# A change to a kernel

A Trainium2 kernel in raw Bass. Each change is traced through the code before it is run; then its result is given, and at the end why.

## The inputs

From the reference program:

~~~python
kernel_name = 'mk_seq_postln_d2_jaxref_r8_61a16f'
~~~

The reference program's inputs, by name, type and shape:

~~~text
L0_attn_hidden_states: float32 [4, 1024, 128]
L0_attn_Wq: float32 [128, 128]
L0_attn_Wk: float32 [128, 128]
L0_attn_Wv: float32 [128, 128]
L0_attn_conv_q: float32 [128, 4]
L0_attn_conv_k: float32 [128, 4]
L0_attn_conv_v: float32 [128, 4]
L0_attn_Wb: float32 [4, 128]
L0_attn_Wmix: float32 [4, 128]
L0_attn_norm_w: float32 [32]
L0_attn_Wo: float32 [128, 128]
L0_ffn_router_w: float32 [8, 128]
L0_ffn_w1: float32 [8, 256, 128]
L0_ffn_w2: float32 [8, 128, 256]
L1_attn_a_param: float32 [128]
L1_attn_w_in: float32 [8, 16, 16]
L1_attn_w_a: float32 [8, 16, 16]
L1_ffn_w1_w: float32 [512, 128]
L1_ffn_w1_s: float32 [512]
L1_ffn_w2_w: float32 [512, 128]
L1_ffn_w2_s: float32 [512]
L1_ffn_h1_w: float32 [512, 512]
L1_ffn_h1_s: float32 [512]
L1_ffn_h2_w: float32 [512, 512]
L1_ffn_h2_s: float32 [512]
L1_ffn_w3_w: float32 [128, 512]
L1_ffn_w3_s: float32 [128]
~~~

## The kernel

This version passes the check below. Parts that the changes do not touch are left out, as marked.

~~~python
from contextlib import ExitStack
import numpy as np
import concourse.bass as bass
import concourse.mybir as mybir
from concourse.alu_op_type import AluOpType as ALU
F32 = mybir.dt.float32
F32R = mybir.dt.float32r
U32 = mybir.dt.uint32
ACT = mybir.ActivationFunctionType
AX = mybir.AxisListType
B, L, D = 4, 1024, 128
NH, DK, C = 4, 32, 32
TOK = 128
NT = L // TOK
W = B * TOK
CN = TOK // C
CT = B * CN
NC = NT * CT
TAPS = 4
HALO = TAPS - 1
# ... lines 21 to 28 left out
SK, SQ, SV, SATT, SKT, SVT = range(6)
NPACK = 6
C_ID, C_MEAN, C_HEAD, C_CAUSAL, C_EYE, C_SEL = 0, 128, 256, 384, 416, 448
# ... lines 32 to 34 left out
def build(nc, io):
    ctx = ExitStack()
    with ctx:
        top = [(nc.sbuf_base + 63) // 64 * 64]
# ... lines 39 to 43 left out
        def over(name, shape, dt, at):
            return nc.alloc_sbuf_tensor_at(name, shape, dt, offset=at)
# ... lines 46 to 57 left out
        head_w = cst[:, C_HEAD:C_HEAD + 128]
# ... lines 59 to 64 left out
        lg = sb("lg", [128, B, E]); mx = sb("mx", [128, B, 8]); mi = sb("mi", [128, B, 8], U32)
        mf = sb("mf", [128, B, 2]); gw = sb("gw", [128, B, 2]); gt2 = sb("gt2", [128, B, 2, E])
        gate = sb("gate", [128, B, E]); iota = sb("iota", [128, E])
        hst = sb("hst", [128, B])
        spv = sb("spv", [128, 12])
        gtT = sb("gtT", [64, W], F32R)
        x1 = sb("x1", [128, W]); x1h = sb("x1h", [128, W], F32R); x1l = sb("x1l", [128, W], F32R)
        x2 = sb("x2", [128, W])
        x3 = sb("x3", [128, W]); x3h = sb("x3h", [128, W], F32R); x3l = sb("x3l", [128, W], F32R)
        acc = sb("acc", [128, W])
        gb = sb("gb", [128, 2, W]); yg = sb("yg", [128, 2, W]); hf = sb("hf", [128, 2, W])
        a1, a2, a3, a4, a5, oT = (sb(n, [128, W]) for n in ("a1", "a2", "a3", "a4", "a5", "oT"))
        temps = top[0]
        m1, m2, m3, m4 = (sb(n, [128, W]) for n in ("m1", "m2", "m3", "m4"))
        f1, f2, f3 = (sb(n, [128, W]) for n in ("f1", "f2", "f3"))
        pk = sb("pk", [128, CT, NPACK, C])
        xt = sb("xt", [128, B, TOK + HALO])
# ... lines 82 to 87 stand in the diff
        qpc = sb("qpc", [128, B, 2, C])
        ws = sb("ws", [128, WCH])
        at_fa = top[0]
        fah = sb("fah", [128, FC, W], F32R); fal = sb("fal", [128, FC, W], F32R)
        at_fb = top[0]
        fbh = sb("fbh", [128, FC, W], F32R); fbl = sb("fbl", [128, FC, W], F32R)
        at_wm = top[0]
        wmh = sb("wmh", [128, WM], F32R); wml = sb("wml", [128, WM], F32R)
        wfh = sb("wfh", [128, WF], F32R); wfl = sb("wfl", [128, WF], F32R)
        assert top[0] <= nc.sbuf_usable_end, top[0]
        wqkv = over("wqkv", [128, 3, 128], F32, temps)
        conv = over("conv", [128, 3, TAPS, 128], F32, temps + 2048)
        tmpv = over("tmpv", [128, 768], F32, temps)
        tmpg = over("tmpg", [128, 256], F32, temps + 4096)
        wtap = over("wtap", [128, 3, TAPS, 128], F32, at_wm)
        wtaph = over("wtaph", [128, 3, TAPS, 128], F32R, at_fa)
        wtapl = over("wtapl", [128, 3, TAPS, 128], F32R, at_fa + 6144)
        stg = over("stg", [128, WM], F32, at_fa)
        kkc = over("kkc", [128, NC, C], F32, at_fb)
        big = over("big", [128, 2, 4096], F32, at_wm)
        apm = big[:, 0, :].rearrange("p (j h i) -> p j h i", j=C, h=NH)
# ... lines 109 to 115 stand in the diff
            wtap_f wtap_hi wtap_done xt_hi xt_ready
            beta_proj qkv_proj qkv_act sq_done ss_done rs_ln rs_act kq_done qn_done kv_tok kexp_done gram_done
            bt_ready beta_tmp beta_tok_done gram_read v_done
            kkt_done kkt_read tinit tv_mul tv_step tg_mul tg_step tt_done tt_read s_zero sp_step
            texp_ready m2_done wu_ready m4_done qp_step os_done s_ready o_copied
            mixl_done mix_act mix_o o_ready osq_done oss_done ors_done og_done wo_done x1_hi
# ... lines 122 to 126 left out
        S = {n: sem(n) for n in names}
        for n in "1234":
            for k in ("y", "mu", "d", "sq", "var", "rs", "x"):
                S[k + n] = sem(f"ln{n}_{k}")
        START = """beta_proj qkv_proj qkv_act sq_done ss_done rs_ln rs_act kq_done qn_done gram_done bt_ready beta_tmp
            gram_read v_done kexp_done ws_lo m2_done wu_ready qp_step os_done s_ready o_copied x1 y2 y4
# ... lines 133 to 140 stand in the diff
            shape = list(ap.shape)
            shape[axis] = n
            return ap.broadcast_to(shape)
        def heads(n):
            return rep(cst[:, C_HEAD:C_HEAD + 128].rearrange("p (o h c) -> p o h c", o=1, h=NH), 1, n)
        def f32(ap):
            return ap.bitcast(F32)
        def by_seq(ap):
            return ap.rearrange("p (b n) -> p b n", b=B)
# ... lines 150 to 155 stand in the diff
            dense(0, 1, None)
            tails(None, 0, 1, None)
            dense(1, 2, None)
            tails(0, 1, 2, None)
            dense(2, 3, 0)
            with eng.Fori(2, NT - 2) as t:
                tails(t - 1, t, t + 1, t - 2)
                dense(t + 1, t + 2, t - 1)
            tails(NT - 3, NT - 2, NT - 1, NT - 4)
            dense(NT - 1, None, NT - 3)
            tails(NT - 2, NT - 1, None, NT - 3)
            dense(None, None, NT - 2)
            tails(NT - 1, None, None, NT - 2)
            dense(None, None, NT - 1)
            tails(None, None, None, NT - 1)
        @block.sync
        def _(sp):
            def load_x(t):
                sp.dma_start(xt[:, :, :], io["xh"][:, bass.ds(t * B, B), :]).then_inc(S["x_in"], 16)
            def load_tile(t):
                sp.wait_ge(*after("y1", t))
                load_x(t)
                sp.wait_ge(*after("o_ready", t))
                sp.dma_start(pk[:, :, 1:, :], io["pack"][:, bass.ds(t * CT, CT), :, :]).then_inc(S["pk_loaded"], 16)
                sp.dma_start(tb[:, :, :, :].rearrange("p b n c -> p (b n) c"),
                             io["tt"][:, bass.ds(t * CT, CT), :]).then_inc(S["tb_in"], 16)
            def store_out(t):
                sp.wait_ge(*after("x4", t + 1))
                sp.dma_start(io["out"][:, bass.ds(t * W, W)], f1[:, :]).then_inc(S["out_stored"], 16)
            sp.dma_start(cst[:, :], io["cst"]).then_inc(S["cst_in"], 16)
            sp.dma_start(wqkv[:, :, :], io["wqkv"]).then_inc(S["conv_in"], 16)
            sp.dma_start(conv[:, :, :, :], io["conv"]).then_inc(S["conv_in"], 16)
            sp.dma_start(vec[:, :], io["vec"]).then_inc(S["w_in"], 16)
            sp.dma_start(wsm[:, :, :], io["wsm"]).then_inc(S["w_in"], 16)
# ... lines 190 to 203 stand in the diff
            sp.dma_start(io["tt"], kkc[:, :, :]).then_inc(S["tt_stored"], 16)
            sp.wait_ge(S["tt_stored"], 16)
            sp.wait_ge(*after("pk_stored", 16 * NT))
            def dense(m, a, f):
                pass
            def tails(f, m, a, l):
                if a is not None and (not isinstance(a, int) or a < NT - 1):
# ... lines 211 to 214 left out
            schedule(sp, dense, tails)
            sp.wait_ge(*after("out_stored", 16 * NT))
        @block.tensor
        def _(pe):
            def mm(out, lhsT, rhs, start=True, stop=True, skip=False):
                return P.matmul(out, lhsT, rhs, start=start, stop=stop, skip_group_check=skip)
            def mm3(out, wh, wl, xh, xl, start=True, stop=True):
                mm(out, wh, xl, start=start, stop=False)
                mm(out, wl, xh, start=False, stop=False)
# ... lines 224 to 230 stand in the diff
                pe.wait_ge(S["xt_ready"], t + 1)
                for m in range(3):
# ... lines 233 to 263 stand in the diff
                    pe.wait_ge(S["kkt_read"], g - 1)
                for j in range(4):
                    i = P.transpose(bank[g % 2][:, j * 128:(j + 1) * 128], kkc[:, :, 4 * g + j], ident)
                i.then_inc(S["kkt_done"], 1)
            pe.wait_ge(S["tv_step"], C - 1)
            pe.wait_ge(S["tg_step"], C - 1)
# ... lines 270 to 280 left out
            pe.wait_ge(*after("ws_lo", NT))
            def mean_product(n, t, src, bk):
                pe.wait_ge(*after("y" + n, t + 1))
                mm(bank[bk][:, :], mean_w, src[:, :]).then_inc(S["mu" + n], 1)
            def var_product(n, t, src, bk):
                pe.wait_ge(S["sq" + n], t + 1)
                mm(bank[bk][:, :], mean_w, src[:, :]).then_inc(S["var" + n], 1)
# ... lines 288 to 322 left out
            def gate_rows(t, e):
                pe.wait_ge(*after("gt_ready", t + 1))
                pe.wait_ge(*after("gb_ready", E * t + e))
                mm(bank[7][:, :], sel[0:40, e:e + 1].broadcast_to([40, 128]), gtT[0:40, :]).then_inc(S["gbp_done"], 1)
# ... lines 327 to 336 left out
            def dense(m, a, f):
# ... lines 338 to 341 left out
                for e in range(E):
# ... lines 343 to 346 left out
                        gate_rows(m, e)
                    if e == 0 and f is not None:
                        output_product(f)
                    if a is not None:
                        (delta_state if e % 2 else delta_attn)(a, e // 2)
# ... lines 352 to 358 stand in the diff
                    if m is not None and e:
                        down(m, e - 1)
                    if a is not None and e % 2 and e < E - 1:
                        delta_wu(a, e // 2 + 1)
                    if f is not None and e == E - 1:
                        if a is not None:
                            pe.wait_ge(*after("mix_act", a + 1))
                        var_product("4", f, f2, 3)
# ... lines 367 to 382 left out
            def hidden(f, o, base, xh, xl, ready, done):
# ... lines 384 to 393 left out
            def tails(f, m, a, l):
# ... lines 395 to 406 left out
                if a is not None:
                    pe.wait_ge(S["osq_done"], a + 1)
                    pe.wait_ge(*after("o_copied", CN * a + CN))
                    mm(bank[2][:, :], head_w, a2[:, :]).then_inc(S["oss_done"], 1)
# ... lines 411 to 420 left out
                if a is not None:
# ... lines 422 to 424 left out
                    mm(bank[3][:, :], wsm[:, 2, :], a3[:, :]).then_inc(S["wo_done"], 1)
                if m is not None:
                    pe.wait_ge(S["x2"], m + 1)
                    mm(bank[0][:, :], wsm[:, 3, :], x2[:, :]).then_inc(S["lru_proj"], 1)
                    mm(bank[1][:, :], wsm[:, 4, :], x2[:, :]).then_inc(S["lru_proj"], 1)
# ... lines 430 to 438 left out
                if a is not None:
                    pe.wait_ge(*after("x1", a + 1))
                    for b in range(B):
                        i = mm(bank[2][:, b * E:(b + 1) * E], x1[:, b * TOK:(b + 1) * TOK], wr[:, :])
# ... lines 443 to 448 left out
                if a is not None:
                    pe.wait_ge(S["gate_ready"], a + 1)
                    for b in range(B):
                        i = mm(bank[3][0:E, b * TOK:(b + 1) * TOK], gate[:, b, :], ident)
# ... lines 453 to 462 left out
        def _(act):
            eps = vec[:, V_EPS:V_EPS + 1]
            l2e = vec[:, V_L2E:V_L2E + 1]
            act.wait_ge(S["w_in"], 32)
            act.wait_ge(S["sp_step"], 1)
# ... lines 468 to 495 stand in the diff
                             ACT.Copy).then_inc(S["kkt_read"], 1)
            act.wait_ge(S["wm_in"], 16)
            act.wait_ge(S["tt_done"], 8)
            for g in range(2):
                c = slice(g * WM // 2, (g + 1) * WM // 2)
                A.activation(wmh[:, c], stg[:, c], ACT.Copy).then_inc(S["wm_hi"], 1)
            def square(n, t, src, dst):
                act.wait_ge(*after("d" + n, t + 1) if n in "134" else (S["d" + n], t + 1))
                A.activation(dst[:, :], src[:, :], ACT.Square).then_inc(S["sq" + n], 1)
            def rstd_ln(n, t, bk, dst):
                act.wait_ge(S["var" + n], t + 1)
                A.activation(dst[:, :], bank[bk][:, :], ACT.Ln, bias=eps).then_inc(S["rs" + n], 1)
            def rstd_exp(n, t, dst):
                act.wait_ge(*after("rs" + n, 2 * t + 1) if n in "34" else (S["rs" + n], 2 * t + 1))
                A.activation(dst[:, :], dst[:, :], ACT.Exp, scale=-0.5).then_inc(S["rs" + n], 1)
            def dense(m, a, f):
                for e in range(E):
                    if m is not None:
# ... lines 514 to 519 left out
                        A.activation(hf[:, 0, :], bank[4][:, :], ACT.Gelu).then_inc(S["gelu_done"], 1)
                        act.wait_ge(*after("dn_done", E * m + max(e - 1, 0)))
                        A.activation(fbh[:, s, :], bank[4][:, :], ACT.Gelu).then_inc(S["gelu_done"], 1)
# ... lines 523 to 526 left out
                        A.activation(hf[:, 1, :], bank[5][:, :], ACT.Gelu).then_inc(S["gelu_done"], 1)
                        act.wait_ge(S["gbp_done"], k + 1)
                        act.wait_ge(*after("yg_ready", E * m + max(e - 1, 0)))
                        A.activation(gb[:, e % 2, :], bank[7][:, :], ACT.Copy).then_inc(S["gb_ready"], 1)
                    if a is not None and e == 5:
                        act.wait_ge(S["mixl_done"], a + 1)
                        act.wait_ge(*after("x1", a))
                        A.activation(a4[:, :], bank[3][:, :], ACT.Tanh, scale=0.5).then_inc(S["mix_act"], 1)
                    if f is not None and e == 3:
                        square("4", f, f1, f2)
            def silu(f, c):
                act.wait_ge(S["g_done"], FC * f + c + 1)
                act.wait_ge(*after("glu_f", FC * f + max(c - 1, 0)))
                A.activation(gb[:, c % 2, :], bank[4 + 2 * (c % 2)][:, :], ACT.Silu,
                             scale=vec[:, V_S1 + c:V_S1 + c + 1]).then_inc(S["g_act"], 1)
            def gelu(f, o, done, acted, v, free, n):
                act.wait_ge(S[done], FC * f + o + 1 + (1 if done in START else 0))
# ... lines 544 to 556 left out
            def tails(f, m, a, l):
                F_, M_, A_, L_ = f is not None, m is not None, a is not None, l is not None
                if F_:
                    act.wait_ge(*after("yg_ready", E * (f + 2 if M_ else NT)))
                    silu(f, 0)
                if A_:
                    act.wait_ge(*after("o_ready", a + 1))
                    A.activation(a2[:, :], a1[:, :], ACT.Square).then_inc(S["osq_done"], 1)
# ... lines 565 to 571 left out
                if A_:
                    act.wait_ge(S["oss_done"], a + 1)
                    A.activation(a5[:, :], bank[2][:, :], ACT.Ln, scale=1.0 / DK, bias=eps).then_inc(S["ors_done"], 1)
# ... lines 575 to 578 left out
                if A_:
                    act.wait_ge(S["ors_done"], 2 * a + 1)
                    A.activation(a5[:, :], a5[:, :], ACT.Exp, scale=-0.5).then_inc(S["ors_done"], 1)
# ... lines 582 to 588 left out
                if M_:
                    act.wait_ge(S["x2"], m + 1)
                    act.wait_ge(S["lru_proj"], 2 * m + 1)
                    A.activation(m1[:, :], bank[0][:, :], ACT.Tanh, scale=0.5).then_inc(S["lru_t"], 1)
                    act.wait_ge(S["lru_proj"], 2 * m + 2)
                    A.activation(m2[:, :], bank[1][:, :], ACT.Tanh, scale=0.5).then_inc(S["lru_t"], 1)
# ... lines 595 to 598 left out
                if M_:
# ... lines 600 to 605 left out
                    A.activation(m4[:, :], m4[:, :], ACT.Ln, scale=-1.0).then_inc(S["lru_l"], 1)
                    act.wait_ge(S["lru_l"], m + 1)
                    A.activation(m4[:, :], m4[:, :], ACT.Exp, scale=0.5).then_inc(S["lru_mult"], 1)
                if A_:
                    rstd_ln("1", a, 3, a4)
                    rstd_exp("1", a, a4)
# ... lines 612 to 619 left out
                if A_:
                    act.wait_ge(S["tk3"], a + 1)
                    A.activation(gw[:, :, 0], gw[:, :, 1], ACT.Tanh, scale=0.5).then_inc(S["th_done"], 1)
                if F_:
                    gelu2(f, 2)
                    gelu2(f, 3)
                if M_:
                    A.preload_act_table_set(LN_EXP)
                    rstd_ln("3", m, 1, m3)
                    rstd_exp("3", m, m3)
# ... lines 630 to 637 stand in the diff
                            conv[:, :, :, :], ALU.mult).then_inc(S["wtap_f"], 1)
# ... lines 639 to 653 stand in the diff
                n, k = C - 1 - j, j + 1
                a = rep(apm[:, j, 3:4, j + 1:C].rearrange("p h (i o) -> p h i o", o=1), 3, k)
                r = rep(tpm[:, 3:4, j:j + 1, 0:k], 2, n)
                m = tmpg[:, 0:n * k].rearrange("p (h i k) -> p h i k", h=1, i=n)
                if j:
                    pool.wait_ge(S["tg_step"], j)
                G.tensor_tensor(m, a, r, ALU.mult).then_inc(S["tg_mul"], 1)
                pool.wait_ge(S["tg_mul"], j + 1)
                o = tpm[:, 3:4, j + 1:C, 0:k]
                G.tensor_tensor(o, o, m, ALU.subtract).then_inc(S["tg_step"], 1)
            pool.wait_ge(S["wm_hi"], 1)
            G.tensor_tensor(wml[:, 0:WM // 2], stg[:, 0:WM // 2], f32(wmh[:, 0:WM // 2]), ALU.subtract)\
                .then_inc(S["wm_lo"], 1)
            pool.wait_ge(S["tt_stored"], 16)
            def t_spread(a, n):
                pool.wait_ge(S["tb_in"], 16 * a + 16)
                pool.wait_ge(*after("m2_done", CN * a + max(n - 1, 0)))
                G.tensor_tensor(texp[:, n % 2, :, :, :], rep(tb[:, :, n:n + 1, :], 2, NH), heads(B), ALU.mult)\
# ... lines 672 to 711 left out
        def _(dve):
            tt, ts, stt = V.tensor_tensor, V.tensor_scalar, V.scalar_tensor_tensor
            dve.wait_ge(S["cst_in"], 16)
            V.tensor_copy(sel[0:40, :], cst[0:40, C_SEL:C_SEL + E])
            V.memset(f32(gtT[:, :]), 0.0)
            V.memset(sexp[:, :, :, :], 0.0)
            V.memset(hst[:, :], 0.0).then_inc(S["s_zero"], 1)
# ... lines 719 to 726 left out
            stt(col(0), ap, -1.0, ap, ALU.mult, ALU.max).then_inc(S["sp_step"], 1)
# ... lines 728 to 730 left out
            sp_op(V.reciprocal(col(3), col(2)))
            sp_op(tt(col(4), col(1), col(3), ALU.mult))
            sp_op(tt(col(5), col(4), col(4), ALU.mult))
            sp_op(ts(col(6), col(5), 1.0 / 17, 1.0 / 15, ALU.mult, ALU.add))
            for k in (13, 11, 9, 7, 5, 3, 1):
                sp_op(tt(col(7), col(6), col(5), ALU.mult))
                sp_op(ts(col(6), col(7), 1.0 / k, None, ALU.add))
            sp_op(tt(col(7), col(6), col(4), ALU.mult))
            sp_op(ts(col(8), ap, 0.0, None, ALU.max))
# ... lines 740 to 783 stand in the diff
            for h in range(NH):
                i = V.memset(big[:, 1, h * C:C * NH * C:NH * C + 1], 1.0)
            i.then_inc(S["tinit"], 1)
            dve.wait_ge(S["kkt_read"], 8)
            dve.wait_ge(S["tinit"], 2)
            for j in range(C - 1):
                n, k = C - 1 - j, j + 1
                a = rep(apm[:, j, 0:3, j + 1:C].rearrange("p h (i o) -> p h i o", o=1), 3, k)
                r = rep(tpm[:, 0:3, j:j + 1, 0:k], 2, n)
# ... lines 793 to 795 left out
                tt(m, a, r, ALU.mult).then_inc(S["tv_mul"], 1)
                dve.wait_ge(S["tv_mul"], j + 1)
                o = tpm[:, 0:3, j + 1:C, 0:k]
                tt(o, o, m, ALU.subtract).then_inc(S["tv_step"], 1)
            for g in range(8):
                dve.wait_ge(S["tt_done"], g + 1)
                tt(kkc[:, :, 4 * g:4 * g + 4].rearrange("p c i -> p i c"),
                   bank[g % 2][:, :].rearrange("p (i c) -> p i c", i=4),
                   rep(beta_tok[:, :].rearrange("p (o c) -> p o c", o=1), 1, 4), ALU.mult).then_inc(S["tt_read"], 1)
            dve.wait_ge(S["wm_hi"], 2)
            tt(wml[:, WM // 2:], stg[:, WM // 2:], f32(wmh[:, WM // 2:]), ALU.subtract).then_inc(S["wm_lo"], 1)
            dve.wait_ge(S["tt_stored"], 16)
            def centre(n, t, buf, bk):
                dve.wait_ge(S["mu" + n], t + 1)
                tt(buf[:, :], buf[:, :], bank[bk][:, :], ALU.subtract).then_inc(S["d" + n], 1)
            def scale(n, t, buf, rs, out):
                dve.wait_ge(*after("rs" + n, 2 * t + 2) if n in "34" else (S["rs" + n], 2 * t + 2))
                return tt(out[:, :], buf[:, :], rs[:, :], ALU.mult)
            def delta_spread(t, n):
# ... lines 815 to 817 left out
                tt(spread[:, :, :, :], rep(bank[0][:, 0:256].rearrange("p (s o c) -> p s o c", s=8, o=1), 2, NH),
                   heads(8), ALU.mult).then_inc(S["wu_ready"], 1)
            def delta_qp(t, n):
                k = CN * t + n
                dve.wait_ge(S["m4_done"], k + 1)
                bk = bank[1][:, 0:256].rearrange("p (b s c) -> p b s c", b=B, s=2)
                tt(qpc[:, :, 0, :], pk[:, n:CT:CN, SQ, :], bk[:, :, 0, :], ALU.subtract).then_inc(S["qp_step"], 1)
                tt(qpc[:, :, 1, :], rep(eye.rearrange("p (o c) -> p o c", o=1), 1, B), bk[:, :, 1, :],
                   ALU.subtract).then_inc(S["qp_step"], 1)
# ... lines 827 to 835 left out
            def gated(m, e):
# ... lines 837 to 840 left out
                tt(yg[:, e % 2, :], bank[6][:, :], gb[:, e % 2, :], ALU.mult).then_inc(S["yg_ready"], 1)
            def dense(m, a, f):
                if a is not None:
                    delta_spread(a, 0)
                for e in range(E):
                    if m is not None:
# ... lines 847 to 850 left out
                        tt(fbl[:, s, :], hf[:, 0, :], f32(fbh[:, s, :]), ALU.subtract).then_inc(S["lo0"], 1)
                        dve.wait_ge(*after("gelu_done", 3 * k + 3))
                        V.tensor_copy(fbh[:, s + 1, :], hf[:, 1, :]).then_inc(S["hi1"], 1)
# ... lines 854 to 860 left out
                    if e == 0:
                        x = m - 1 if m is not None else f + 1 if f is not None else NT
                        if not isinstance(x, int) or 0 <= x < NT:
                            if f is not None:
                                dve.wait_ge(*after("y4", f + 1))
                            scale("3", x, m1, m3, x3).then_inc(S["x3_hi"], 1)
                            dve.wait_ge(S["x3_hi"], 2 * x + 1)
                            V.tensor_copy(x3h[:, :], x3[:, :]).then_inc(S["x3_hi"], 1)
                            dve.wait_ge(S["x3_hi"], 2 * x + 2)
                            tt(x3l[:, :], x3[:, :], f32(x3h[:, :]), ALU.subtract).then_inc(S["x3_ready"], 1)
# ... lines 871 to 876 left out
                if a is not None:
                    vT = pk[:, :, SV, :]
                    dve.wait_ge(*after("o_copied", CN * a + CN))
                    tt(by_chunk(a3[:, :]), by_chunk(oT[:, :]), vT, ALU.subtract).then_inc(S["mix_o"], 1)
                    dve.wait_ge(*after("mix_act", a + 1))
                    dve.wait_ge(S["mix_o"], 2 * a + 1)
                    stt(a3[:, :], a4[:, :], 1.0, a3[:, :], ALU.add, ALU.mult).then_inc(S["mix_o"], 1)
                    dve.wait_ge(S["mix_o"], 2 * a + 2)
                    stt(by_chunk(a1[:, :]), by_chunk(a3[:, :]), 0.5, vT, ALU.mult, ALU.add).then_inc(S["o_ready"], 1)
                if m is not None:
# ... lines 887 to 889 left out
                    tt(m1[:, :], acc[:, :], yg[:, (E - 1) % 2, :], ALU.add).then_inc(S["y2"], 1)
            def tails(f, m, a, l):
                F_, M_, A_, L_ = f is not None, m is not None, a is not None, l is not None
                def glu(c):
# ... lines 894 to 896 left out
                    if c == 0:
                        dve.wait_ge(*after("lo1", E * (f + 2 if M_ else NT)))
                    dve.wait_ge(*after("fa_ready", FC * f + max(c - 1, 0)))
                    stt(hf[:, c % 2, :], bank[5 + 2 * (c % 2)][:, :], vec[:, V_S2 + c:V_S2 + c + 1],
                        gb[:, c % 2, :], ALU.mult, ALU.mult).then_inc(S["glu_f"], 1)
                    dve.wait_ge(*after("glu_f", k + 1))
                    V.tensor_copy(fah[:, c, :], hf[:, c % 2, :]).then_inc(S["glu_hi"], 1)
                def hi(o, acted, done, dst, used, n):
                    dve.wait_ge(S[acted], FC * f + o + 1)
                    dve.wait_ge(*after(used, n))
                    V.tensor_copy(dst[:, o, :], hf[:, o % 2, :]).then_inc(S[done], 1)
# ... lines 908 to 925 left out
                if M_:
                    scale("2", m, m1, m3, x2).then_inc(S["x2"], 1)
                if L_:
                    scale("4", l, f1, f3, f1).then_inc(S["x4"], 1)
                hi1(0)
                hi1(1)
                if A_:
                    dve.wait_ge(S["wo_done"], a + 1)
                    tt(by_seq(a1[:, :]), by_seq(bank[3][:, :]), xv, ALU.add).then_inc(S["y1"], 1)
                    centre("1", a, a1, 2)
                if M_:
                    dve.wait_ge(S["lru_t"], 2 * m + 1)
                    stt(m1[:, :], m1[:, :], 1.0, x2[:, :], ALU.add, ALU.mult).then_inc(S["lru_gx"], 1)
                    dve.wait_ge(S["lru_a"], 2 * m + 1)
                    ts(m4[:, :], m4[:, :], 1.0, -1e-19, ALU.subtract, ALU.min).then_inc(S["lru_m"], 1)
                    dve.wait_ge(S["lru_mult"], m + 1)
                    dve.wait_ge(S["lru_gx"], m + 1)
                    stt(m1[:, :], m1[:, :], 0.5, m4[:, :], ALU.mult, ALU.mult).then_inc(S["lru_b"], 1)
# ... lines 944 to 950 left out
                    V.tensor_copy(hst[:, :], m2[:, TOK - 1:W:TOK]).then_inc(S["hst_ready"], 1)
                    tt(m1[:, :], m2[:, :], x2[:, :], ALU.add).then_inc(S["y3"], 1)
                if A_:
                    dve.wait_ge(*after("gelu_done", 3 * E * a))
                    scale("1", a, a1, a4, x1).then_inc(S["x1_hi"], 1)
                    dve.wait_ge(S["x1_hi"], 2 * a + 1)
                    V.tensor_copy(x1h[:, :], x1[:, :]).then_inc(S["x1_hi"], 1)
                    dve.wait_ge(S["x1_hi"], 2 * a + 2)
                    tt(x1l[:, :], x1[:, :], f32(x1h[:, :]), ALU.subtract).then_inc(S["x1"], 1)
# ... lines 960 to 963 left out
                if A_:
# ... lines 965 to 973 left out
                    tt(gw[:, :, 1], mx[:, :, 0], mx[:, :, 1], ALU.subtract).then_inc(S["tk3"], 1)
# ... lines 975 to 978 left out
                    V.tensor_copy(mf[:, :, :], mi[:, :, 0:2]).then_inc(S["tk4"], 1)
# ... lines 980 to 986 left out
                if A_:
                    dve.wait_ge(S["th_done"], a + 1)
                    ts(gw[:, :, 1], gw[:, :, 0], -0.5, 0.5, ALU.mult, ALU.add).then_inc(S["tk6"], 1)
                    dve.wait_ge(S["tk6"], 2 * a + 1)
                    ts(gw[:, :, 0], gw[:, :, 0], 0.5, 0.5, ALU.mult, ALU.add).then_inc(S["tk6"], 1)
                    dve.wait_ge(S["tk6"], 2 * a + 2)
                    dve.wait_ge(S["tk5"], a + 1)
                    for s in range(2):
                        i = tt(gt2[:, :, s, :], gt2[:, :, s, :], rep(gw[:, :, s:s + 1], 2, E), ALU.mult)
                    i.then_inc(S["tk7"], 1)
                    dve.wait_ge(S["tk7"], a + 1)
                    tt(gate[:, :, :], gt2[:, :, 0, :], gt2[:, :, 1, :], ALU.add).then_inc(S["gate_ready"], 1)
                hi2(2)
                hi2(3)
                if A_:
                    dve.wait_ge(S["gtp_done"], a + 1)
                    V.tensor_copy(gtT[0:E, :], bank[3][0:E, :]).then_inc(S["gt_hi"], 1)
                    dve.wait_ge(S["gt_hi"], a + 1)
                    tt(gtT[32:32 + E, :], bank[3][0:E, :], f32(gtT[0:E, :]), ALU.subtract).then_inc(S["gt_ready"], 1)
            schedule(dve, dense, tails)
def _layout(a):
    f = lambda n: np.asarray(a[n], dtype=np.float32)
# ... lines 1009 to 1015 stand in the diff
    rep = lambda m: np.repeat(m, DK, axis=0).T
    def blocks(w):
        out = np.zeros((128, 128), np.float32)
        s = w.shape[1]
        for h in range(w.shape[0]):
            out[h * s:(h + 1) * s, h * s:(h + 1) * s] = w[h]
        return out
    wsm = np.stack([rep(f("L0_attn_Wb")), rep(f("L0_attn_Wmix")), f("L0_attn_Wo").T,
                    blocks(f("L1_attn_w_in")), blocks(f("L1_attn_w_a"))], axis=1)
    p = np.arange(128)
    cst = np.zeros((128, N_CONST), np.float32)
    cst[:, C_ID:C_ID + 128] = np.eye(128)
    cst[:, C_MEAN:C_MEAN + 128] = 1.0 / D
    cst[:, C_HEAD:C_HEAD + 128] = (p[:, None] // DK) == (p[None] // DK)
    cst[:, C_CAUSAL:C_CAUSAL + 32] = np.arange(32)[None] >= (p[:, None] % 32)
    cst[:, C_EYE:C_EYE + 32] = np.arange(32)[None] == (p[:, None] % 32)
    for e in range(E):
        cst[[e, 32 + e], C_SEL + e] = 1.0
    vec = np.zeros((128, N_VEC), np.float32)
    cols = lambda v: v.reshape(-1, 128).T
# ... lines 1036 to 1052 left out
def program(nc, ins):
    io = {n: nc.dram_tensor(f"in_{n}", v.shape, F32, kind="ExternalInput").ap() for n, v in ins.items()}
    io["out"] = nc.dram_tensor("out_0", (128, NT * W), F32, kind="ExternalOutput").ap()
    io["pack"] = nc.dram_tensor("pack", (128, NC, NPACK - 1, C), F32, kind="Internal").ap()
    io["tt"] = nc.dram_tensor("tt", (128, NC, C), F32, kind="Internal").ap()
# ... lines 1058 to 1067 left out
~~~

## The check

Each version is built for the chip and then run in the instruction-level simulator with its race detector on. The run must end, and the outputs must be finite and agree with the reference within bounds. A version can fail by a data race, a semaphore race, a deadlock, NaN or inf, wrong values, a read of memory that it has not written, or a refusal by the build. The simulator fills memory that was never written with NaN and refuses most reads of bytes that still belong to an earlier tile.

## Change 1, to the kernel above

~~~diff
--- before.py
+++ after.py
@@ -82,6 +82,7 @@
         xv = xt[:, :, HALO:HALO + TOK]
         xth = sb("xth", [128, B, TOK + HALO], F32R); xtl = sb("xtl", [128, B, TOK + HALO], F32R)
         tb = sb("tb", [128, B, CN, C])
+        at_texp = top[0]
         texp = sb("texp", [128, 2, B, NH, C])
         spread = sb("spread", [128, 8, NH, C])
         sexp = sb("sexp", [128, B, NH, DK])
@@ -109,7 +110,14 @@
         tpr = big[:, 1, :].rearrange("p (i n) -> p i n", i=C)
         tpm = big[:, 1, :].rearrange("p (i h j) -> p h i j", h=NH, i=C)
         bank = [ps(f"bank{i}") for i in range(8)]
-        t1, t2, t3, t4, t5 = a1, a2, a3, a4, a5
+        i1 = at_wm + 6144
+        xsh = [xth, over("xth1", [128, B, TOK + HALO], F32R, i1)]
+        xsl = [xtl, over("xtl1", [128, B, TOK + HALO], F32R, i1 + 2112)]
+        pks = [pk, over("pk1", [128, CT, NPACK, C], F32, i1 + 4224)]
+        act_kqv = [[a3, a4, a5], [over(n, [128, W], F32, i1 + 16512 + 2048 * i) for i, n in enumerate(("k1", "q1", "v1"))]]
+        squ = [[a1, a2], [f1, f2]]
+        rnorm = [[hf[:, 0, :], hf[:, 1, :]], [acc[:, :], f3[:, :]]]
+        kspread = [spread, over("spread1", [128, 8, NH, C], F32, at_texp)]
         O_G, O_U, O_H1, O_H2, O_W3 = 0, FF, 2 * FF, 2 * FF + FC * FF, 2 * FF + 2 * FC * FF
         O_UP, O_DN = 0, E * HID
         names = """w_in cst_in conv_in x_in pk_stored pk_loaded tb_in fw_in ws_in ws_hi ws_lo wm_in wm_hi wm_lo tt_stored
@@ -133,8 +141,10 @@
             dn_done lo0 lo1 gelu_done yg_ready acc_ready gb_ready w3_done gt_ready rs3 d3 d1 lg_ready mix_act
             hst_ready out_stored pk_stored fa_ready h1_done h2_done fb_ready x4 o_ready y1 rs4 d4 x3_ready
             g_act glu_f""".split()
+        CREDIT = {n: 1 for n in START}
+        CREDIT.update(qn_done=2, kq_done=3, gram_read=3, gram_done=3, ss_done=3, v_done=2, pk_stored=17, qkv_proj=4)
         def after(name, n):
-            return S[name], n + (1 if name in START else 0)
+            return S[name], n + CREDIT.get(name, 0)
         block = ctx.enter_context(nc.Block())
         V, A, P, G = nc.vector, nc.scalar, nc.tensor, nc.gpsimd
         def rep(ap, axis, n):
@@ -150,6 +160,12 @@
         LN_EXP = "natural_log_exp_and_others"
         def by_chunk(ap):
             return ap.rearrange("p (c i) -> p c i", c=CT)
+        def tiles_of_stage1(eng, body):
+            with eng.Fori(0, NT // 2 - 1) as u:
+                for s in range(2):
+                    body(u * 2 + s, s)
+            for t in (NT - 2, NT - 1):
+                body(t, t % 2)
         def schedule(eng, dense, tails):
             dense(None, 0, None)
             tails(None, None, 0, None)
@@ -190,14 +206,23 @@
             sp.dma_start(wr[:, :], io["wr"]).then_inc(S["fw_in"], 16)
             sp.dma_start(iota[:, :], io["iota"]).then_inc(S["fw_in"], 16)
             load_x(0)
-            with sp.Fori(0, NT) as t:
+            def load_ws(t):
                 sp.wait_ge(*after("ws_lo", t))
                 sp.dma_start(ws[:, :], io["wf"][:, bass.ds(t * WCH, WCH)]).then_inc(S["ws_in"], 16)
-                sp.wait_ge(*after("beta_proj", t + 1))
-                sp.wait_ge(S["xt_ready"], t + 1)
-                sp.dma_start(xt[:, :, :], io["xh"][:, bass.ds((t + 1) * B, B), :]).then_inc(S["x_in"], 16)
+            def next_x(t):
+                sp.wait_ge(*after("beta_proj", t))
+                sp.wait_ge(S["xt_ready"], t)
+                load_x(t)
+            def stage1(t, s):
+                if not isinstance(t, int) or t + 2 < NT:
+                    next_x(t + 2)
+                if not isinstance(t, int) or t + 1 < NT:
+                    load_ws(t + 1)
                 sp.wait_ge(*after("gram_read", 2 * t + 2))
-                sp.dma_start(io["pack"][:, bass.ds(t * CT, CT), :, :], pk[:, :, 1:, :]).then_inc(S["pk_stored"], 16)
+                sp.dma_start(io["pack"][:, bass.ds(t * CT, CT), :, :], pks[s][:, :, 1:, :]).then_inc(S["pk_stored"], 16)
+            load_ws(0)
+            next_x(1)
+            tiles_of_stage1(sp, stage1)
             sp.wait_ge(*after("qkv_proj", 3 * NT))
             sp.dma_start(stg[:, :], io["wm"]).then_inc(S["wm_in"], 16)
             sp.wait_ge(S["tt_read"], 8)
@@ -224,7 +249,7 @@
                 return mm(out, wh, xh, start=False, stop=stop)
             def flat(ap):
                 return ap.rearrange("p h c -> p (h c)")
-            def project(t):
+            def project(t, s):
                 pe.wait_ge(S["x_in"], 16 * t + 16)
                 pe.wait_ge(*after("bt_ready", t))
                 mm(by_seq(bank[3][:, :]), wsm[:, 0, :], xv).then_inc(S["beta_proj"], 1)
@@ -233,31 +258,31 @@
                     pe.wait_ge(*after("qkv_act", 3 * t + m))
                     for k in range(TAPS):
                         i = mm3(by_seq(bank[m][:, :]), wtaph[:, m, k, :], wtapl[:, m, k, :],
-                                xth[:, :, k:k + TOK], xtl[:, :, k:k + TOK], start=k == 0, stop=k == TAPS - 1)
+                                xsh[s][:, :, k:k + TOK], xsl[s][:, :, k:k + TOK], start=k == 0, stop=k == TAPS - 1)
                     i.then_inc(S["qkv_proj"], 1)
-            def squares(t):
+            def squares(t, s):
                 for m in range(2):
                     pe.wait_ge(*after("sq_done", 2 * t + m + 1))
                     pe.wait_ge(*after("rs_ln", 2 * t))
-                    mm(bank[4 + m][:, :], head_w, [t1, t2][m][:, :]).then_inc(S["ss_done"], 1)
-            def gram(t):
+                    mm(bank[4 + m][:, :], head_w, squ[s][m][:, :]).then_inc(S["ss_done"], 1)
+            def gram(t, s):
                 for g in range(2):
                     pe.wait_ge(*after("qn_done", t + 1))
                     pe.wait_ge(*after("kexp_done", 2 * t + g + 1))
                     pe.wait_ge(*after("gram_read", 2 * t))
                     for c in range(8):
-                        i = mm(bank[6 + g][:, c * 64:(c + 1) * 64], flat(spread[:, c, :, :]),
-                               flat(pk[:, g * 8 + c, SK:SQ + 1, :]))
+                        i = mm(bank[6 + g][:, c * 64:(c + 1) * 64], flat(kspread[g][:, c, :, :]),
+                               flat(pks[s][:, g * 8 + c, SK:SQ + 1, :]))
                     i.then_inc(S["gram_done"], 1)
             pe.wait_ge(S["w_in"], 32)
             pe.wait_ge(S["wtap_done"], 1)
-            project(0)
-            with pe.Fori(0, NT - 1) as t:
-                squares(t)
-                project(t + 1)
-                gram(t)
-            squares(NT - 1)
-            gram(NT - 1)
+            def stage1(t, s):
+                squares(t, s)
+                if not isinstance(t, int) or t + 1 < NT:
+                    project(t + 1, 1 - s)
+                gram(t, s)
+            project(0, 0)
+            tiles_of_stage1(pe, stage1)
             pe.wait_ge(*after("gram_read", 2 * NT))
             for g in range(8):
                 if g >= 2:
@@ -352,7 +377,7 @@
                     if f is not None and e == 1:
                         mean_product("4", f, f1, 3)
                     if a is not None and e == 4:
-                        pe.wait_ge(S["x_in"], 16 * (NT + 1) + 16 * a + 16)
+                        pe.wait_ge(S["x_in"], 16 * NT + 16 * a + 16)
                         if f is not None:
                             pe.wait_ge(*after("d4", f + 1))
                         mm(by_seq(bank[3][:, :]), wsm[:, 1, :], xv).then_inc(S["mixl_done"], 1)
@@ -468,28 +493,30 @@
             A.activation(spv[:, 1:2], spv[:, 0:1], ACT.Exp, scale=-1.0).then_inc(S["sp_step"], 1)
             act.wait_ge(S["wtap_f"], 1)
             A.activation(wtaph[:, :, :, :], wtap[:, :, :, :], ACT.Copy).then_inc(S["wtap_hi"], 1)
-            with act.Fori(0, NT) as t:
-                dst = [t3, t4, t5]
+            def stage1(t, s):
                 for m in range(3):
+                    dst = act_kqv[s][m]
                     act.wait_ge(*after("qkv_proj", 3 * t + m + 1))
-                    act.wait_ge(*after("qn_done", t) if m < 2 else after("v_done", t))
-                    A.activation(dst[m][:, :], bank[m][:, :], ACT.Silu).then_inc(S["qkv_act"], 1)
+                    act.wait_ge(*(after("kq_done", 2 * (t - 1)) if m < 2 else after("v_done", t - 1)))
+                    A.activation(dst[:, :], bank[m][:, :], ACT.Silu).then_inc(S["qkv_act"], 1)
                     if m < 2:
                         act.wait_ge(*after("qkv_act", 3 * t + m + 1))
-                        act.wait_ge(*after("ss_done", 2 * t))
-                        A.activation([t1, t2][m][:, :], dst[m][:, :], ACT.Square).then_inc(S["sq_done"], 1)
+                        act.wait_ge(*after("ss_done", 2 * (t - 1)))
+                        A.activation(squ[s][m][:, :], dst[:, :], ACT.Square).then_inc(S["sq_done"], 1)
                 act.wait_ge(*after("beta_proj", t + 1))
                 act.wait_ge(*after("beta_tmp", t))
                 A.activation(gb[:, 0, :], bank[3][:, :], ACT.Tanh, scale=0.5).then_inc(S["bt_ready"], 1)
+                for m in range(2):
+                    act.wait_ge(*after("ss_done", 2 * t + m + 1))
+                    act.wait_ge(*after("kq_done", 2 * (t - 1)))
+                    A.activation(rnorm[s][m], bank[4 + m][:, :], ACT.Ln, bias=l2e).then_inc(S["rs_ln"], 1)
+                for m in range(2):
+                    act.wait_ge(*after("rs_ln", 2 * t + m + 1))
+                    A.activation(rnorm[s][m], rnorm[s][m], ACT.Exp, scale=-0.5).then_inc(S["rs_act"], 1)
                 act.wait_ge(S["ws_in"], 16 * t + 16)
                 A.activation(wfh[:, bass.ds(t * WCH, WCH)], ws[:, :], ACT.Copy).then_inc(S["ws_hi"], 1)
-                for m in range(2):
-                    act.wait_ge(*after("ss_done", 2 * t + m + 1))
-                    act.wait_ge(*after("kq_done", 2 * t))
-                    A.activation(hf[:, m, :], bank[4 + m][:, :], ACT.Ln, bias=l2e).then_inc(S["rs_ln"], 1)
-                for m in range(2):
-                    act.wait_ge(*after("rs_ln", 2 * t + m + 1))
-                    A.activation(hf[:, m, :], hf[:, m, :], ACT.Exp, scale=-0.5).then_inc(S["rs_act"], 1)
+            tiles_of_stage1(act, stage1)
+            act.wait_ge(*after("pk_stored", 16 * NT))
             for g in range(8):
                 act.wait_ge(S["kkt_done"], g + 1)
                 A.activation(apm[:, 4 * g:4 * g + 4, :, :].rearrange("p j h i -> p (j h i)"), bank[g % 2][:, :],
@@ -630,8 +657,8 @@
             schedule(act, dense, tails)
         @block.gpsimd
         def _(pool):
-            for name in START:
-                pool.sem_inc(S[name], 1)
+            for name, n in CREDIT.items():
+                pool.sem_inc(S[name], n)
             pool.wait_ge(S["cst_in"], 16)
             pool.wait_ge(S["conv_in"], 32)
             G.tensor_tensor(wtap[:, :, :, :], rep(wqkv[:, :, :].rearrange("p m (o n) -> p m o n", o=1), 2, TAPS),
@@ -639,15 +666,16 @@
             pool.wait_ge(S["wtap_hi"], 1)
             G.tensor_tensor(wtapl[:, :, :, :], wtap[:, :, :, :], f32(wtaph[:, :, :, :]), ALU.subtract)\
                 .then_inc(S["wtap_done"], 1)
-            with pool.Fori(0, NT) as t:
+            def stage1(t, s):
                 for g in range(2):
-                    pool.wait_ge(*after("qn_done", t + 1))
-                    pool.wait_ge(*after("gram_done", 2 * t + g))
-                    G.tensor_tensor(spread[:, :, :, :], rep(pk[:, g * 8:(g + 1) * 8, SK:SK + 1, :], 2, NH),
+                    pool.wait_ge(*after("kq_done", 2 * t + 1))
+                    pool.wait_ge(*after("gram_done", 2 * t + g - 1))
+                    G.tensor_tensor(kspread[g][:, :, :, :], rep(pks[s][:, g * 8:(g + 1) * 8, SK:SK + 1, :], 2, NH),
                                     heads(8), ALU.mult).then_inc(S["kexp_done"], 1)
                 pool.wait_ge(S["ws_hi"], t + 1)
                 cs = bass.ds(t * WCH, WCH)
                 G.tensor_tensor(wfl[:, cs], ws[:, :], f32(wfh[:, cs]), ALU.subtract).then_inc(S["ws_lo"], 1)
+            tiles_of_stage1(pool, stage1)
             pool.wait_ge(S["kkt_read"], 8)
             pool.wait_ge(S["tinit"], 2)
             for j in range(C - 1):
@@ -740,44 +768,46 @@
             sp_op(stt(col(9), col(7), 2.0, col(8), ALU.mult, ALU.add))
             sp_op(ts(col(10), col(9), -4.0, None, ALU.mult))
             sp_op(ts(col(11), col(9), -8.0, None, ALU.mult))
-            def split_x(t):
+            def split_x(t, s):
                 dve.wait_ge(S["x_in"], 16 * t + 16)
-                dve.wait_ge(*after("qkv_proj", 3 * t))
-                V.tensor_copy(xth[:, :, :], xt[:, :, :]).then_inc(S["xt_hi"], 1)
+                dve.wait_ge(*after("qkv_proj", 3 * (t - 1)))
+                V.tensor_copy(xsh[s][:, :, :], xt[:, :, :]).then_inc(S["xt_hi"], 1)
                 dve.wait_ge(S["xt_hi"], t + 1)
-                tt(xtl[:, :, :], xt[:, :, :], f32(xth[:, :, :]), ALU.subtract).then_inc(S["xt_ready"], 1)
-            def stage1(t):
-                dve.wait_ge(*after("pk_stored", 16 * t))
-                dve.wait_ge(*after("gram_done", 2 * t))
-                src = [t3, t4]
-                for m in range(2):
+                tt(xsl[s][:, :, :], xt[:, :, :], f32(xsh[s][:, :, :]), ALU.subtract).then_inc(S["xt_ready"], 1)
+            def stage1(t, s):
+                p = pks[s]
+                k, q, v = act_kqv[s]
+                dve.wait_ge(*after("pk_stored", 16 * (t - 1)))
+                dve.wait_ge(*after("gram_done", 2 * (t - 1)))
+                for m, src in enumerate((k, q)):
                     dve.wait_ge(*after("rs_act", 2 * t + m + 1))
-                    tt(pk[:, :, SK + m, :], by_chunk(src[m][:, :]), by_chunk(hf[:, m, :]), ALU.mult)\
+                    tt(p[:, :, SK + m, :], by_chunk(src[:, :]), by_chunk(rnorm[s][m]), ALU.mult)\
                         .then_inc(S["kq_done"], 1)
                 dve.wait_ge(*after("kq_done", 2 * t + 1))
-                V.transpose(pk[:, :, SKT, :], pk[:, :, SK, :]).then_inc(S["qn_done"], 1)
+                V.transpose(p[:, :, SKT, :], p[:, :, SK, :]).then_inc(S["qn_done"], 1)
                 dve.wait_ge(*after("qkv_act", 3 * t + 3))
-                V.transpose(pk[:, :, SVT, :], by_chunk(t5[:, :])).then_inc(S["kv_tok"], 1)
-                V.tensor_copy(pk[:, :, SV, :], by_chunk(t5[:, :])).then_inc(S["v_done"], 1)
+                V.transpose(p[:, :, SVT, :], by_chunk(v[:, :])).then_inc(S["kv_tok"], 1)
+                V.tensor_copy(p[:, :, SV, :], by_chunk(v[:, :])).then_inc(S["v_done"], 1)
                 dve.wait_ge(*after("bt_ready", t + 1))
                 V.transpose(yg[:, 0, :], gb[:, 0, :]).then_inc(S["beta_tmp"], 1)
                 dve.wait_ge(*after("beta_tmp", t + 1))
                 ts(beta_tok[:, bass.ds(t * CT, CT)], yg[:, 0, 0:W:C], 0.5, 0.5, ALU.mult, ALU.add)\
                     .then_inc(S["beta_tok_done"], 1)
+                if not isinstance(t, int) or t + 2 < NT:
+                    split_x(t + 2, s)
                 dve.wait_ge(S["beta_tok_done"], t + 1)
                 for g in range(2):
                     bk = bank[6 + g][:, :].rearrange("p (c s i) -> p c s i", c=8, s=2)
                     dve.wait_ge(*after("gram_done", 2 * t + g + 1))
-                    tt(pk[:, g * 8:(g + 1) * 8, SATT, :], bk[:, :, 1, :],
+                    tt(p[:, g * 8:(g + 1) * 8, SATT, :], bk[:, :, 1, :],
                        rep(causal.rearrange("p (o i) -> p o i", o=1), 1, 8), ALU.mult)
                     tt(kkc[:, bass.ds(t * CT + g * 8, 8), :], bk[:, :, 0, :],
                        rep(beta_tok[:, bass.ds(t * CT + g * 8, 8)].rearrange("p (c o) -> p c o", o=1), 2, C),
                        ALU.mult).then_inc(S["gram_read"], 1)
-            split_x(0)
-            with dve.Fori(0, NT - 1) as t:
-                split_x(t + 1)
-                stage1(t)
-            stage1(NT - 1)
+            split_x(0, 0)
+            split_x(1, 1)
+            tiles_of_stage1(dve, stage1)
+            dve.wait_ge(*after("pk_stored", 16 * NT))
             dve.wait_ge(S["wtap_done"], 1)
             V.memset(big[:, 1, :], 0.0).then_inc(S["tinit"], 1)
             dve.wait_ge(S["tinit"], 1)
@@ -1009,7 +1039,7 @@
     T = lambda m: np.ascontiguousarray(m.T)
     x = f("L0_attn_hidden_states")
     xp = np.pad(x, ((0, 0), (HALO, 0), (0, 0)))
-    xh = np.stack([xp[b, t * TOK:t * TOK + TOK + HALO].T for t in list(range(NT)) + [NT - 1] for b in range(B)], axis=1)
+    xh = np.stack([xp[b, t * TOK:t * TOK + TOK + HALO].T for t in range(NT) for b in range(B)], axis=1)
     order = ("k", "q", "v")
     wqkv = np.stack([f(f"L0_attn_W{m}").T for m in order], axis=1)
     conv = np.stack([np.broadcast_to(f(f"L0_attn_conv_{m}").T[None], (128, TAPS, 128)) for m in order], axis=1)
~~~

### Trace

1. Hunks in order.
- `at_texp` records the offset of `texp`.
- New overlays: `xth1`, `xtl1`, `pk1`, `k1`, `q1`, `v1` above `at_wm + 6144`; `spread1` on `texp`; set 1 of `squ` is f1/f2 and set 1 of `rnorm` is acc/f3.
- `CREDIT` gives several semaphores 2, 3, 4 or 17 in place of 1.
- `tiles_of_stage1` walks tiles 0..5 in a loop of two, then 6 and 7.
- SP: x loads run two tiles ahead, ws loads one ahead, and stores come from `pks[s]`.
- PE: buffer sets in `project`, `squares`, `gram`; the x_in base becomes 16*NT.
- ACT: buffer sets, the wfh copy moved later, a new pk_stored wait.
- Pool: credits, and `kexp` into `kspread[g]`.
- DVE: `split_x(t + 2, s)` inside stage1, buffer sets, a new pk_stored wait.
- Host: xh has NT tiles.

2. Do the overlays collide? `wtap` is 3*4*128*4 = 6144 bytes, so i1 starts at its end. `xth1` is 4*131*4 = 2096 in a slot of 2112, `xtl1` the same. `pk1` is 16*6*32*4 = 12288 and ends at i1+16512. The three W buffers end at i1+22656 = at_wm+28800. `big` is 32768 bytes there, and the base code already used it after filling `wfh`, so `wfh` lies above. `spread1` is 8*4*32*4 = 4096, equal to `texp`. `conv` ends at temps+8192, exactly where f1 starts. No collision in space.

3. Is the at_wm area reused too early? DVE clears big[1] (at_wm+16384 up), over the tail of pk1 and over k1/q1/v1, after `after("pk_stored", 16 * NT)`. The last ACT Square reads feed sq_done, ss_done, rs_ln, rs_act, which DVE waited on. Pool's read of pk1 feeds kexp_done, then gram_done, then DVE. ACT writes apm over xth1/xtl1 and the head of pk1 after kkt_done and its own pk_stored wait; PE issued kkt after gram_read 2*NT. Pool writes `texp` only after tb_in, loaded behind tt_stored. These close.

4. Engine-only credits. Tile 2 reusing set 0:
- kq_done wait 2*1+3 = 5 is credit 3 plus both of tile 0.
- v_done wait 1+2 = 3 is tile 0.
- ss_done 2+3 = 5 is tile 0.
- qkv_proj in split_x(2) is 3+4 = 7, the three of tile 0.
- DVE gram_done 2+3 = 5 is tile 0.

Pool at t=1, g=0 waits 1+3 = 4, gram 0 of tile 0, the reader of kspread[0]; g=1 waits 5. Pool's kq_done wait 2t+1+3 is the k of tile t. Each of these is incremented by one in-order engine, apart from the start credit. At t=0 the thresholds are 1 or 2 and the credit alone meets them. PE's gram_read 2t+3 still guards banks 6 and 7, and rs_ln 2t guards banks 4 and 5.

5. Can the order deadlock? DVE stage1(0) asks for x_in 48 in split_x(2). SP issues that load in its stage1(0) after beta_proj 2, from PE project(1), which needs bt_ready of tile 0 from ACT. ACT reaches it after qkv of tile 0. PE then runs gram(0), and DVE reads it after the split. For tile 3, DVE's split_x(5) needs load 5, issued in SP stage1(3) after gram_read of tile 2, which DVE already gave. ACT's ws_in for tile t comes from load_ws(t) in SP stage1(t-1), ahead of SP's gram_read wait. At tiles 6 and 7 the guards drop the loads of 8. No cycle is visible.

6. x_in: eight loads in stage 1, so 128; the first load of phase 2 reaches 144 = 16*8+0+16, matching the new PE line. Each x load waits `xt_ready` t and `beta_proj`, so only one is in flight. The loop reaches t=5 with load 7, inside NT tiles. ws_in is likewise one in flight, through ws_lo.

7. pk_stored is incremented by DMAs. Credit is 17 and DVE waits `after("pk_stored", 16 * (t - 1))`: 1 at t=0, 17 at t=1, 33 at t=2, 81 at t=5, 113 at t=7. Before the change the wait was 16t+1 ahead of stage1(t), so store t-1 had landed before store t could be issued. What holds store 1 until store 0 lands now? SP stage1(1) waits beta_proj, xt_ready, ws_lo and gram_read 4. DVE stage1(1) waited only for 17, which the credit meets. None of these is a wait on store 0's own count.

8. Hence no wait on `pk_stored` keeps two successive stores (from pk and pk1) from being in flight on one semaphore. DVE then waits for 33 = 17+16 before overwriting pk for tile 2. With both in flight, sixteen increments can be a mixture of both stores' engines. The Trainium skill, on DMA, says exactly this: two DMAs in flight sharing one semaphore let a wait pass before the first has landed, and completion is not FIFO per issuing engine. SP's own queue gives no order between them.

9. Does another wait cover it? DVE's gram_done, rs_act and kq_done waits say nothing of the store; its x_in wait in `split_x(3)` is for a load that SP issues behind store 0. SP waits on pk_stored only after the tile loop. The same form of wait recurs at 49 for tile 3 and through 113. The final waits for 16*NT+17 take all the stores and are sound. If 33 were met by a mixture, DVE would write pk while store 0 still reads it, which is the data side of the same fault.

10. Weighing. Space, engine credits, x_in counts and progress hold. The defect is the intermediate wait on pk_stored with two DMAs outstanding, which different increments can meet. It is structural rather than dependent on timing; numerically, store 0 would usually land well before. The forecast is a semaphore race reported at the DVE wait for tile 2, with the remaining doubt being whether the detector orders DMAs of one queue.

Verdict before the run: it fails with a semaphore race (chance of passing: 35 in 100).

### Result

The version failed with a semaphore race.

~~~text
SemaphoreRace: SP (I-215) increments semaphore 104:pk_stored from 113 to 129 and is not ordered after DVE (I-5410)'s wait for it >= 113, which can be met by SP (I-209) (incremented it to 113) and also by this update: on hardware the wait may pass after either.
~~~

## Trying a fix

Steps 7 and 8 found this fault. The message names the wait at tile 7: with the credit of 17, store 5 (I-209) reaches 113, DVE at tile 7 waits for 113, and store 6 (I-215) is unordered. SP must see store t-1 landed before issuing store t.

~~~diff
--- before.py
+++ after.py
@@ -219,4 +219,5 @@
                 if not isinstance(t, int) or t + 1 < NT:
                     load_ws(t + 1)
+                sp.wait_ge(*after("pk_stored", 16 * t))
                 sp.wait_ge(*after("gram_read", 2 * t + 2))
                 sp.dma_start(io["pack"][:, bass.ds(t * CT, CT), :, :], pks[s][:, :, 1:, :]).then_inc(S["pk_stored"], 16)
~~~

Before store t, SP now waits for 16*t+17, the full count of stores 0 to t-1. Store t-1 is then ordered after every increment that DVE's wait at tile t counts. Tile 0 needs only the credit, and a store needs no later engine work to land, so no deadlock arises. The x and ws loads stay ahead of the wait. What remains is a second fault hidden behind the first, in an overlay or a credit. Chance of passing: 85 in 100.

The patched version passed the check.

The pass confirms that the patched stores satisfy the detector and that the check finds no second fault behind the first; it was not run on a chip. The patch cures the fault by keeping one store in flight. It gives up the overlap of two stores, and "The x and ws loads stay ahead of the wait" holds within one tile's `stage1`; those issued for the next tile queue behind it. The buffer sets and credits stay.

## Why change 1 failed

The Trainium skill's page on DMA decides it: with two DMAs in flight on one semaphore, a wait can pass before the earlier has landed. An increment left out of the count is safe when it is ordered after the wait or after the increments counted. DVE's old wait, `16 * t` with credit 1, gave the first order. A chip is exposed too: DVE could overwrite `pk1` while store 5 still reads it (not run).

The trace in hindsight. The forecast of a semaphore race was right. Steps 7 and 8 decided it.

Step 10 is false in "reported at the DVE wait for tile 2": the wait named is tile 7's. The wait for 33 has the same form, but there SP issued x load 3 after store 0 and DVE waited for that load in `split_x(3)` before its `gram_read` of tile 1, while no x load follows store 5; the message does not say why the later one was named.

Step 4 is false in "the thresholds are 1 or 2": Pool's `gram_done` wait at t=0, g=1 is 0+1-1+3 = 3, still met by the credit of 3. Step 6 is false in "Each x load waits": `load_x(0)` waits for nothing, though one load in flight still holds.

The result settles step 10's doubt for this pair only: store 5 and store 6, both issued by SP, are not taken as ordered. Step 2's "`wfh` lies above" rests on the pass of the version before the change, since `WM` is not printed.

To carry over. When double buffering relaxes a wait on a DMA semaphore by one transfer, check whether the issuer can now have two transfers in flight on it; if so, an intermediate count no longer identifies which transfer landed.
